# A change to a kernel

A Trainium2 kernel in raw Bass. Each change is traced through the code before it is run; then its result is given, and at the end why.

## The kernel

This version passes the check below. Parts that the changes do not touch are left out, as marked.

~~~python
from contextlib import ExitStack
import concourse.bass as bass
from concourse import mybir
F32 = mybir.dt.float32
BF16 = mybir.dt.bfloat16
U32 = mybir.dt.uint32
I32 = mybir.dt.int32
ALU = mybir.AluOpType
ACT = mybir.ActivationFunctionType
AX = mybir.AxisListType
P = 128
B, S, D = 16, 256, 128
H, HD = 16, 8
HH = H // 2
BLK = S // P
JOBS = 2 * B
E, F = 8, 512
# ... lines 18 to 27 left out
ROW = 2 * D + 4
TOKEN_AT = 2 * D
REGION = TOK + P
TILES = TOK // P + E - 1
NOWHERE = 1 << 20
def layer_of(job):
    return 0 if job < B else 1
# ... lines 35 to 40 left out
        for par in range(2):
# ... lines 42 to 45 left out
        for par in range(2):
# ... lines 47 to 58 left out
def hold(eng, sem, value):
    eng.wait_ge(sem, value)
    if not isinstance(value, int):
        eng.sem_inc(HOLDS[eng.engine], 1)
def is_job(k):
    return 0 <= k < JOBS
def seq_postln_kernel(nc, x, Wq, Wk, Wv, Wo, bo, ln1_g, ln1_b, ln2_g, ln2_b, wq, bq, wk, bk, wv, bv,
                      wo, bo1, gate_w, gate_b, w1, b1, w2, b2, out):
    with ExitStack() as ctx:
        def sb(name, shape, dt=F32):
            return ctx.enter_context(nc.sbuf_tensor(name, shape, dt))
        def psum(name, shape):
            return ctx.enter_context(nc.psum_tensor(name, shape, F32))
        def sem(name):
            return ctx.enter_context(nc.semaphore(name))
        parts_dram = nc.dram_tensor("parts_dram", [2, 2 * TERMS, HD, H, S], BF16).ap()
        x1_dram = nc.dram_tensor("x1_dram", [B, S, D], F32).ap()
        rows_dram = nc.dram_tensor("rows_dram", [E * REGION + P, ROW], F32).ap()
# ... lines 77 to 80 left out
        below_b = sb("below_b", [P, P], BF16)
        ones_b = sb("ones_b", [P, P], BF16)
# ... lines 83 to 90 left out
        ln2_all = sb("ln2_all", [P, 2, D])
        gate_w_sb = sb("gate_w_sb", [P, E])
        gate_b_all = sb("gate_b_all", [P, E])
        rev = sb("rev", [P, E])
        expert_no = sb("expert_no", [P, E])
        region_at = sb("region_at", [P, E])
# ... lines 97 to 104 left out
        xin = sb("xin", [P, 2, BLK, D])
        xres = sb("xres", [P, 2, BLK, D])
        xhat = sb("xhat", [P, BLK, D])
# ... lines 108 to 113 left out
        negmax = sb("negmax", [P, 2, HH, BLK])
        m_rest = sb("m_rest", [P, HH * BLK])
        m_parts = sb("m_parts", [P, TERMS, HH * BLK], BF16)
        m_rows = sb("m_rows", [TERMS * HH * BLK, 2, P], BF16)
        probs = sb("probs", [P, 2, UNITS[1], 512])
        oT = sb("oT", [P, 2, S])
        rden = sb("rden", [P, 2, BLK, HH])
        o = sb("o", [P, BLK, D])
        ooT = sb("ooT", [P, S])
        xb = sb("xb", [P, BLK, D])
        y = sb("y", [P, BLK, D])
        st_in = sb("st_in", [P, BLK, 6])
        mv_in = sb("mv_in", [P, BLK, 2])
        ve_in = sb("ve_in", [P, BLK])
        rstd_in = sb("rstd_in", [P, BLK])
        st_y = sb("st_y", [P, BLK, 6])
        mv_y = sb("mv_y", [P, BLK, 2])
        ve_y = sb("ve_y", [P, BLK])
        rstd_y = sb("rstd_y", [P, BLK])
        yn = sb("yn", [P, 2, BLK, D])
        yg = sb("yg", [P, BLK, D])
        rows = sb("rows", [P, 2, BLK, ROW])
        token_no = sb("token_no", [P, BLK])
        part_no = sb("part_no", [P, 1])
        hnT = sb("hnT", [P, S])
        logits = sb("logits", [P, BLK, E])
# ... lines 140 to 150 stand in the diff
        pad_u = sb("pad_u", [P, E], U32)
        count_i = sb("count_i", [P, E], I32)
        tiles_f = sb("tiles_f", [P, E])
# ... lines 154 to 165 left out
        tT = sb("tT", [P, 3, D])
# ... lines 167 to 176 left out
        ps_acc = [psum(f"ps_acc{b}", [P, 512]) for b in range(2)]
        ps_mv = psum("ps_mv", [P, 512])
        ps_x = psum("ps_x", [P, 512])
# ... lines 180 to 188 left out
        x1_out = [sem(f"x1_out{p}") for p in range(2)]
        rows_out = [sem(f"rows_out{p}") for p in range(2)]
# ... lines 191 to 207 left out
        x_turned = sem("x_turned")
# ... lines 209 to 228 left out
        y_rstd = sem("y_rstd")
        y_normed = sem("y_normed")
        in_stats = sem("in_stats")
        in_moments = sem("in_moments")
        in_var = sem("in_var")
        in_rstd = sem("in_rstd")
        xhat_ready = sem("xhat_ready")
        y_gained = sem("y_gained")
        rows_ready = sem("rows_ready")
        hn_turned = sem("hn_turned")
        hnT_ready = sem("hnT_ready")
        gated = sem("gated")
        logits_read = sem("logits_read")
        route_step = sem("route_step")
# ... lines 243 to 248 stand in the diff
        t_turned = sem("t_turned")
        tT_ready = sem("tT_ready")
        mid_scored = sem("mid_scored")
# ... lines 252 to 257 left out
        z_moments = sem("z_moments")
        z_var = sem("z_var")
        z_rstd = sem("z_rstd")
# ... lines 261 to 268 stand in the diff
        block = ctx.enter_context(nc.Block())
        @block.sync
        def _(sp):
            def load_input(i, par, n, d):
                k, g, p = n + d, i + (par + d) // 2, (par + d) % 2
                if k >= 2:
                    hold(sp, x_turned, 2 * i + par + d - 1)
                if layer_of(k) == 0:
                    src = x[2 * g + p]
                else:
                    hold(sp, x1_out[p], 16 * (g - B // 2 + 1))
                    src = x1_dram[2 * g + p - B]
                sp.dma_start(xin[:, p], src.rearrange("(b p) f -> p b f", p=P)).then_inc(xin_in[p], 16)
# ... lines 282 to 298 left out
            def load_ops(i, par, n, d, hf):
# ... lines 300 to 306 left out
                heads = slice(hf * HH, (hf + 1) * HH)
# ... lines 308 to 320 left out
            def store_x1(i, par, n):
                g, p = i + (par - 1) // 2, (par - 1) % 2
                hold(sp, y_normed, 2 * i + par)
                sp.dma_start(x1_dram[2 * g + p].rearrange("(b p) f -> p b f", p=P), yn[:, p]).then_inc(x1_out[p], 16)
# ... lines 325 to 330 left out
            for t, v in enumerate((bq, bk)):
                sp.dma_start(bqk[:, t:t + 1], v.unsqueeze(1)).then_inc(consts_in, 16)
            for t, v in enumerate((ln1_g, ln1_b)):
                sp.dma_start(ln1[:, t:t + 1], v.unsqueeze(1)).then_inc(consts_in, 16)
            sp.dma_start(bv_all[:], bv.partition_broadcast(P)).then_inc(consts_in, 16)
            for t, v in enumerate((ln2_g, ln2_b)):
                sp.dma_start(ln2_all[:, t], v.partition_broadcast(P)).then_inc(consts_in, 16)
            sp.dma_start(gate_w_sb[:], gate_w).then_inc(consts_in, 16)
            sp.dma_start(gate_b_all[:], gate_b.partition_broadcast(P)).then_inc(consts_in, 16)
# ... lines 340 to 360 left out
        def _(pe):
            def max_unit(i, par, n, hf, u):
# ... lines 363 to 390 left out
                last.then_inc(max_scored, 1)
            def exp_unit(i, par, n, hf, u):
# ... lines 393 to 412 left out
                last.then_inc(exp_scored, 1)
            def probs_v(i, par, n, d, hf, g):
# ... lines 415 to 429 left out
                for w in range(4):
# ... lines 431 to 437 left out
                    last = nc.tensor.matmul(ps_acc[hf][32 * w:32 * w + 32, q0:S], v_aug[:, p, kb, h, :], rhs,
                                            start=(g == 0), stop=(g == 3), skip_group_check=True)
                if g == 3:
                    last.then_inc(pv_done, 1)
            def turn_max(i, par, n, d, hf):
# ... lines 443 to 448 left out
                nc.tensor.matmul(ps_mv[0:TERMS * HH * BLK, 0:P], m_parts[:].rearrange("p t h -> p (t h)"), ident_b[:],
                                 start=True, stop=True, skip_group_check=True).then_inc(m_turned, 1)
            def score_v(i, par, n):
# ... lines 452 to 456 left out
                for blk in range(BLK):
                    last = nc.tensor.matmul(ps_mv[:, blk * P:(blk + 1) * P], xT[:, p, blk * P:(blk + 1) * P],
                                            w_in[:, layer_of(k), 2], start=True, stop=True, skip_group_check=True)
                last.then_inc(v_scored, 1)
            def turn_x(i, par, n):
# ... lines 462 to 466 left out
                else:
                    pe.wait_ge(xhat_ready, job - B + 1)
# ... lines 469 to 471 left out
                if is_job(n - 2) and layer_of(n - 2) == 1:
                    pe.wait_ge(logits_read, job - 5 - B + 1)
                for blk in range(BLK):
                    last = nc.tensor.transpose(ps_x[:, blk * P:(blk + 1) * P], src[:, blk, :], ident[:])
                last.then_inc(x_turned, 1)
            def score_qk(i, par, n):
                k, p = n + 3, (par + 3) % 2
                pe.wait_ge(xT_ready, 2 * i + par + 4)
                for t in range(2):
                    last = nc.tensor.matmul(ps_x[:, t * S:(t + 1) * S], w_in[:, layer_of(k), t], xT[:, p],
                                            start=(t == 0), stop=(t == 1), skip_group_check=True)
                last.then_inc(qk_scored, 1)
            def turn_o(i, par, n, d, hf):
                job = 2 * i + par + d
                pe.wait_ge(acc_copied, 2 * job + hf + 1)
                for blk in range(BLK):
                    last = nc.tensor.transpose(ps_acc[hf][:, blk * P:(blk + 1) * P], oT[:, hf, blk * P:(blk + 1) * P], ident[:])
                last.then_inc(o_turned, 1)
            def turn_oo(i, par, n):
                pe.wait_ge(o_ready, 2 * (2 * i + par))
                for blk in range(BLK):
                    last = nc.tensor.transpose(ps_acc[1][:, blk * P:(blk + 1) * P], o[:, blk, :], ident[:])
                last.then_inc(oo_turned, 1)
            def project(i, par, n):
                pe.wait_ge(ooT_ready, 2 * i + par)
                for blk in range(BLK):
                    last = nc.tensor.matmul(ps_acc[1][:, blk * P:(blk + 1) * P], ooT[:, blk * P:(blk + 1) * P],
                                            w_out[:, layer_of(n - 1)], start=True, stop=True, skip_group_check=True)
                last.then_inc(projected, 1)
            def turn_hn(i, par, n):
                pe.wait_ge(rows_ready, 2 * i + par - 1 - B)
                if is_job(n + 2):
                    pe.wait_ge(qk_rested, 2 * i + par + 3)
                if n - 3 >= B:
                    pe.wait_ge(slots_ready, 2 * i + par - 2 - B)
                for blk in range(BLK):
                    last = nc.tensor.transpose(ps_x[:, blk * P:(blk + 1) * P], rows[:, par, blk, 0:D], ident[:])
                last.then_inc(hn_turned, 1)
            def gate(i, par, n):
                pe.wait_ge(hnT_ready, 2 * i + par - 1 - B)
                for blk in range(BLK):
                    last = nc.tensor.matmul(ps_x[:, blk * E:(blk + 1) * E], hnT[:, blk * P:(blk + 1) * P], gate_w_sb[:],
                                            start=True, stop=True, skip_group_check=True)
                last.then_inc(gated, 1)
            def rank(i, par, n):
# ... lines 517 to 526 stand in the diff
                units = max(UNITS[layer_of(k)] for k in (n, n + 1) if is_job(k)) if is_job(n) or is_job(n + 1) else 8
                for u in range(units):
                    if is_job(n + 1) and u < UNITS[layer_of(n + 1)]:
# ... lines 530 to 560 left out
                    if u == 5 and hf == 0 and is_job(n - 1):
                        project(i, par, n)
                    if u == 4 and hf == 1 and is_job(n + 3):
# ... lines 564 to 570 stand in the diff
                step(i, par, n, 1)
            run_slots(pe, slot)
            pe.wait_ge(plan_ready, 1)
            pe.wait_ge(experts_in, 16 * 2 * E)
            pe.wait_ge(bias_rows_in, 16 * 2 * TERMS)
            def turn_t(i, t):
# ... lines 577 to 579 left out
                nc.tensor.transpose(ps_x[:, 0:P], trow[:, t % 6, 0:D], ident[:]).then_inc(t_turned, 1)
            def mid_t(i, t, number):
                e = pe.value_load(tile_e_i[0:1, bass.ds(number, 1)], min_val=0, max_val=E - 1)
# ... lines 583 to 586 left out
                nc.tensor.matmul(bank[:], ones_b[0:TERMS, :], b1_parts[:, bass.ds(e * F, F)], start=True, stop=False,
                                 skip_group_check=True)
                nc.tensor.matmul(bank[:], tT[:, t % 3], w1_sb[:, bass.ds(e * F, F)], start=False, stop=True,
                                 skip_group_check=True).then_inc(mid_scored, 1)
            def turn_mid(i, t):
# ... lines 592 to 595 left out
                for c in range(FC):
                    last = nc.tensor.transpose(bank[:, c * P:(c + 1) * P], mid[:, t % 3, c * P:(c + 1) * P], ident[:])
                last.then_inc(mid_turned, 1)
            def y_t(i, t, number):
# ... lines 600 to 603 left out
                nc.tensor.matmul(ps_mv[:, 0:D], ones_b[0:TERMS, :], b2_parts[:, bass.ds(e * D, D)], start=True, stop=False,
                                 skip_group_check=True)
                for c in range(FC):
                    last = nc.tensor.matmul(ps_mv[:, 0:D], midT[:, t % 3, c * P:(c + 1) * P],
                                            w2_sb[:, bass.ds(e * F + c * D, D)], start=False, stop=(c == FC - 1),
                                            skip_group_check=True)
                last.then_inc(y_scored, 1)
# ... lines 611 to 622 left out
        def _(act):
# ... lines 624 to 638 left out
            def copy_xT(i, par, n):
                k, p = n + 3, (par + 3) % 2
                job = 2 * i + par + 3
                act.wait_ge(x_turned, job + 1)
                if k >= 2:
                    act.wait_ge(v_scored, job - 1)
                if layer_of(k) == 0:
                    ins = nc.scalar.activation(xT[:, p], ps_x[:, 0:S], ACT.Copy)
                else:
                    ins = nc.scalar.activation(xT[:, p], ps_x[:, 0:S], ACT.Identity, bias=ln1[:, 1:2], scale=ln1[:, 0:1])
                ins.then_inc(xT_ready, 1)
            def first_qk(i, par, n):
# ... lines 651 to 660 left out
                ins.then_inc(qk_first, 1)
# ... lines 662 to 665 left out
            def copy_acc(i, par, n, d, hf):
# ... lines 667 to 671 left out
                nc.scalar.activation(oT[:, hf], ps_acc[hf][:, 0:S], ACT.Copy).then_inc(acc_copied, 1)
            def copy_ooT(i, par, n):
# ... lines 674 to 676 left out
                nc.scalar.activation(ooT[:], ps_acc[1][:, 0:S], ACT.Copy).then_inc(ooT_ready, 1)
            def copy_hnT(i, par, n):
                act.wait_ge(hn_turned, 2 * i + par - 1 - B)
                if n - 3 >= B:
                    act.wait_ge(gated, 2 * i + par - 2 - B)
                nc.scalar.activation(hnT[:], ps_x[:, 0:S], ACT.Copy).then_inc(hnT_ready, 1)
# ... lines 683 to 716 left out
            def copy_tT(i, t):
# ... lines 718 to 720 left out
                nc.scalar.activation(tT[:, t % 3], ps_x[:, 0:P], ACT.Copy).then_inc(tT_ready, 1)
# ... lines 722 to 734 left out
        def _(dve):
            def reduce_unit(i, par, n, hf, u):
# ... lines 737 to 743 left out
                if l == 1 or u < 4:
                    blk = u // 4 if l == 1 else 1
                    h = 2 * (u % 4)
                    dst, src = negmax[:, hf, h:h + 2, blk], ps_max[u % 2][:].rearrange("p (a s) -> p a s", a=2)
                else:
                    h = 4 * (u - 4)
                    dst, src = negmax[:, hf, h:h + 4, 0], ps_max[u % 2][:].rearrange("p (a s) -> p a s", a=4)
                nc.vector.tensor_reduce(dst, src, AX.X, ALU.max, negate=True).then_inc(max_reduced, 1)
            def rest_qk(i, par, n):
                k, p = n + 3, (par + 3) % 2
                job = 2 * i + par + 3
                dve.wait_ge(qk_first, job + 1)
                if k >= 1:
                    dve.wait_ge(qk_split, job)
                if layer_of(k) == 0:
                    ins = nc.vector.tensor_tensor(rest[:], ps_x[:].rearrange("p (t s) -> p t s", t=2), parts[:, p, 0:6:5],
                                                  ALU.subtract)
                else:
                    for t in range(2):
                        ins = nc.vector.scalar_tensor_tensor(out=rest[:, t], in0=ps_x[:, t * S:(t + 1) * S],
                                                             scalar=bqk[:, t:t + 1], in1=parts[:, p, 5 * t],
                                                             op0=ALU.add, op1=ALU.subtract)
                ins.then_inc(qk_rested, 1)
            def copy_v(i, par, n):
                k, p = n + 1, (par + 1) % 2
                job = 2 * i + par + 1
                dve.wait_ge(v_scored, job + 1)
                if k >= 2:
                    dve.wait_ge(pv_done, 2 * (job - 1))
                for blk in range(BLK):
                    src = ps_mv[:, blk * P:(blk + 1) * P].rearrange("p (w a d) -> p w a d", w=HH, a=2)
                    for a in range(2):
                        dst = v_aug[:, p, blk, a:H:2, 16 * a:16 * a + HD]
                        if layer_of(k) == 0:
                            ins = nc.vector.tensor_copy(dst, src[:, :, a])
                        else:
                            ins = nc.vector.tensor_tensor(dst, src[:, :, a],
# ... lines 781 to 792 stand in the diff
                nc.vector.tensor_tensor(o[:, :, hf * HH * HD:(hf + 1) * HH * HD].rearrange("p b (h c) -> p b h c", h=HH),
                                        heads[:, :, :, 0:HD],
                                        rden[:, hf].unsqueeze(3).to_broadcast([P, BLK, HH, HD]),
                                        ALU.mult).then_inc(o_ready, 1)
            def add_residual(i, par, n):
                job = 2 * i + par - 1
# ... lines 799 to 806 stand in the diff
            def y_statistics(i, par, n):
                job = 2 * i + par - 1
                dve.wait_ge(y_ready, job + 1)
                if n >= 2:
                    dve.wait_ge(y_moments, job)
# ... lines 812 to 832 stand in the diff
                ins.then_inc(y_normed, 1)
            def input_statistics(i, par, n):
                k, p = n + 3, (par + 3) % 2
                job = 2 * i + par + 3 - B
                dve.wait_ge(xin_in[p], 16 * (i + (par + 3) // 2 + 1))
                if k > B:
                    dve.wait_ge(in_moments, job)
# ... lines 840 to 903 stand in the diff
            nc.vector.memset(v_aug[:], 0.0).then_inc(zeros_ready, 1)
            dve.wait_ge(zeros_ready, 1)
            for a in range(2):
                ins = nc.vector.memset(v_aug[:, :, :, a:H:2, 16 * a + HD:16 * a + HD + 1].rearrange("p j b h c -> p (j b) h c"), 1.0)
            ins.then_inc(zeros_ready, 1)
            dve.wait_ge(biases_in, 32)
            step_no = 0
            for src, dst in ((b1_in, b1_bf), (b2_in, b2_bf)):
                for t in range(TERMS):
                    nc.vector.tensor_copy(dst[:, t], src[:, t]).then_inc(bias_split, 1)
                    step_no += 1
                    dve.wait_ge(bias_split, step_no)
                    if t < TERMS - 1:
                        nc.vector.tensor_tensor(src[:, t + 1], src[:, t], dst[:, t], ALU.subtract).then_inc(bias_split, 1)
# ... lines 918 to 947 stand in the diff
            dve.wait_ge(consts_in, 16 * N_CONSTS)
            run_slots(dve, slot)
            plan = [0]
            def chained(ins):
                ins.then_inc(plan_step, 1)
                plan[0] += 1
# ... lines 954 to 962 stand in the diff
            chained(nc.vector.tensor_copy(ends[:, 0], count_i[:]))
            for t, by in enumerate((1, 2, 4)):
                nc.vector.tensor_copy(ends[:, t + 1, 0:by], ends[:, t, 0:by])
                chained(nc.vector.tensor_tensor(ends[:, t + 1, by:E], ends[:, t, by:E], ends[:, t, 0:E - by], ALU.add))
            chained(nc.vector.tensor_tensor(starts[:], ends[:, 3], ends[:, 0], ALU.subtract))
            ends_b = ends[:, 3].unsqueeze(1).to_broadcast(per_tile)
            starts_b = starts[:].unsqueeze(1).to_broadcast(per_tile)
            nc.vector.tensor_tensor(past[:], tile_no[:], ends_b, ALU.is_ge)
            chained(nc.vector.tensor_tensor(mine[:], tile_no[:], starts_b, ALU.is_ge))
            nc.vector.tensor_tensor(row_terms[:], tile_no[:], starts_b, ALU.subtract)
            chained(nc.vector.tensor_tensor(mine[:], mine[:], past[:], ALU.subtract))
            chained(nc.vector.tensor_scalar(row_terms[:], row_terms[:], float(P), None, ALU.mult))
            chained(nc.vector.tensor_tensor(row_terms[:], row_terms[:], region_at[:].unsqueeze(1).to_broadcast(per_tile), ALU.add))
            nc.vector.tensor_copy(over[:], past[:, :, E - 1])
            chained(nc.vector.tensor_tensor(row_terms[:], row_terms[:], mine[:], ALU.mult))
            nc.vector.tensor_reduce(tile_row[:], row_terms[:], AX.X, ALU.add)
            chained(nc.vector.tensor_tensor(mine[:], mine[:], expert_no[:].unsqueeze(1).to_broadcast(per_tile), ALU.mult))
# ... lines 980 to 990 left out
            def add_t(i, t):
# ... lines 992 to 995 left out
                nc.vector.tensor_tensor(z[:, r], ps_mv[:, 0:D], trow[:, t % 6, D:2 * D], ALU.add).then_inc(z_ready, 1)
# ... lines 997 to 1000 left out
            def out_t(i, t):
# ... lines 1002 to 1005 left out
                nc.vector.tensor_scalar(zout[:, r], z[:, r], zmv[:, r, 0:1], zrstd[:, r:r + 1],
                                        ALU.subtract, ALU.mult).then_inc(z_out, 1)
# ... lines 1008 to 1016 left out
        def _(pool):
# ... lines 1018 to 1028 left out
            def split_max(i, par, n, d, hf):
# ... lines 1030 to 1039 left out
                nc.gpsimd.tensor_tensor(m_rest[:], src, m_parts[:, 0], ALU.subtract).then_inc(m_step, 1)
# ... lines 1041 to 1043 left out
                nc.gpsimd.tensor_tensor(m_parts[:, 2], m_rest[:], m_parts[:, 1], ALU.subtract).then_inc(m_split, 1)
            def third_qk(i, par, n):
                p = (par + 2) % 2
                hold(pool, qk_second, 2 * i + par + 3)
                nc.gpsimd.tensor_tensor(parts[:, p, 2:4], rest[:], parts[:, p, 1:5:3], ALU.subtract).then_inc(qk_split, 1)
            def add_bias(i, par, n):
                hold(pool, xres_in[par], 16 * (i + 1))
                if n >= 1:
                    hold(pool, y_ready, 2 * i + par)
                nc.gpsimd.tensor_tensor(xb[:], xres[:, par], bo_all[:, layer_of(n)].unsqueeze(1).to_broadcast([P, BLK, D]),
                                        ALU.add).then_inc(xb_ready, 1)
# ... lines 1055 to 1069 stand in the diff
                hold(pool, y_ready, job + B + 1)
                if n - 3 >= B:
# ... lines 1072 to 1090 stand in the diff
                n_const[0] += 1
                hold(pool, consts_ready, n_const[0])
            made(nc.gpsimd.memset(ones_b[:], 1.0))
            made(nc.gpsimd.affine_select(out=ident_b[:], in_=ones_b[:], compare_op=ALU.is_equal, fill=0.0, base=0,
                                         pattern=[[1, P]], channel_multiplier=-1))
            made(nc.gpsimd.tensor_copy(ident[:], ident_b[:]))
            made(nc.gpsimd.affine_select(out=below_b[:], in_=ones_b[:], compare_op=ALU.is_gt, fill=0.0, base=0,
                                         pattern=[[1, P]], channel_multiplier=-1))
            made(nc.gpsimd.tensor_scalar(causal_b[:], below_b[:], MASKED, None, ALU.mult))
            made(nc.gpsimd.memset(zero_rows[:], 0.0))
            made(nc.gpsimd.memset(minus_half[:], -0.5))
# ... lines 1102 to 1108 stand in the diff
            made(nc.gpsimd.memset(pad_rows[:], 0.0))
            made(nc.gpsimd.iota(pad_rows[:, TOKEN_AT:TOKEN_AT + 1].bitcast(I32), [[0, 1]], base=NOWHERE, channel_multiplier=0))
            assert n_const[0] == CONST_STEPS
            nc.gpsimd.dma_start(b1_in[:, 0], b1.rearrange("e (c f) -> (e c) f", f=P)).then_inc(biases_in, 16)
            nc.gpsimd.dma_start(b2_in[:, 0], b2).then_inc(biases_in, 16)
            nc.gpsimd.dma_start(rows_dram[E * REGION:E * REGION + P], pad_rows[:]).then_inc(tail_out, 16)
            zero_fill = nc.gpsimd.to_reg(0.0)
            for r in range(2):
                nc.gpsimd.memset(rows[:, r, :, TOKEN_AT:ROW], 0.0)
            hold(pool, consts_in, 16 * N_CONSTS)
            def step(i, par, n, hf):
                for u in range(8):
# ... lines 1121 to 1123 left out
                        if hf == 1 and is_job(n + 1):
                            split_max(i, par, n, 1, 0)
                    if u == 1 and hf == 0 and is_job(n + 2):
# ... lines 1127 to 1141 stand in the diff
                    hold(pool, bias_split, 10)
                    for t in range(TERMS):
                        nc.gpsimd.dma_start(b1_parts[t:t + 1, :], b1_bf[:, t]).then_inc(bias_rows_in, 16)
                        nc.gpsimd.dma_start(b2_parts[t:t + 1, :], b2_bf[:, t]).then_inc(bias_rows_in, 16)
# ... lines 1146 to 1151 stand in the diff
                nc.gpsimd.indirect_dma_start(
                    out=rows_dram, out_offset=bass.IndirectOffsetOnAxis(ap=pad_u[:, e:e + 1], axis=0),
                    in_=pad_rows[:], in_offset=None).then_inc(pads_out, 16)
            def deviation_t(i, t):
                r = t % 3
                hold(pool, z_moments, 6 * i + t + 1)
                nc.gpsimd.tensor_scalar(zve[:, r:r + 1], zmv[:, r, 1:2], EPS, None, ALU.add).then_inc(z_var, 1)
                hold(pool, z_var, 6 * i + t + 1)
                nc.gpsimd.tensor_tensor(zrstd[:, r:r + 1], zve[:, r:r + 1], minus_half[:, 0:1], ALU.pow).then_inc(z_rstd, 1)
            def scatter_t(i, t):
                r = t % 3
                hold(pool, z_out, 6 * i + t + 1)
                nc.gpsimd.indirect_dma_start(
                    out=out_rows, out_offset=bass.IndirectOffsetOnAxis(ap=trow[:, t % 6, TOKEN_AT:TOKEN_AT + 1].bitcast(U32), axis=0),
                    in_=zout[:, r], in_offset=None, bounds_check=TOK - 1, oob_is_err=False).then_inc(out_out[r], 16)
# ... lines 1167 to 1173 left out
        def _(sp):
# ... lines 1175 to 1179 left out
            def load_t(i, t):
# ... lines 1181 to 1183 left out
                sp.dma_start(trow[:, t % 6], rows_dram[bass.ds(at_row, P)]).then_inc(trow_in[t % 6], 16)
# ... lines 1185 to 1211 left out
~~~

## The check

Each version is built for the chip and then run in the instruction-level simulator with its race detector on. The run must end, and the outputs must be finite and agree with the reference within bounds. A version can fail by a data race, a semaphore race, a deadlock, NaN or inf, wrong values, a read of memory that it has not written, or a refusal by the build. The simulator fills memory that was never written with NaN and refuses most reads of bytes that still belong to an earlier tile. The race detector takes semaphore waits and drains, with what follows from them, as order. Queue order serves between TensorE's matmuls and transposes, except in the row-tile case below; on another engine it does not order a compute instruction's write after an earlier compute instruction's read, whatever the distance. It also counts as data races, when nothing orders them, two engines on one PSUM bank and 32-partition quadrant, reads included; two matmuls from different row tiles of one tiling mode into one bank and quadrant; and two Pool instructions in which different Q7 cores both read or both write the same 16 partitions, the cores being counted from each operand's start partition. A wait on an engine's compute instruction covers its earlier compute instructions. Most reads of SBUF or PSUM bytes last written under another tensor's name are refused, padding included.

## Change 1, to the kernel above

~~~diff
--- before.py
+++ after.py
@@ -140,11 +140,9 @@
         top = sb("top", [P, BLK])
         is_top = sb("is_top", [P, BLK, E])
         first = sb("first", [P, BLK])
-        onehot = sb("onehot", [P, BLK, E])
         onehot_b = sb("onehot_b", [P, BLK, E], BF16)
-        base = sb("base", [P, 3, E])
+        base = sb("base", [P, E])
         at = sb("at", [P, BLK, E])
-        slot_f = sb("slot_f", [P, BLK])
         slot_u = sb("slot_u", [P, 2, BLK], U32)
         pad_rows = sb("pad_rows", [P, ROW])
         pad_at = sb("pad_at", [P, E])
@@ -243,6 +241,7 @@
         onehot_ready = sem("onehot_ready")
         ranked = sem("ranked")
         rank_step = sem("rank_step")
+        base_moved = sem("base_moved")
         slots_ready = sem("slots_ready")
         plan_step = sem("plan_step")
         plan_ready = sem("plan_ready")
@@ -261,8 +260,8 @@
         z_out = sem("z_out")
         for e in (nc.vector, nc.gpsimd, nc.sync):
             HOLDS[e.engine] = sem(f"holds{len(HOLDS) % 3}")
-        ROUTE_STEPS = 4
-        RANK_STEPS = 5
+        ROUTE_STEPS = 3
+        RANK_STEPS = 2
         N_CONSTS = 8 + 2 + 2 + 3 + 2 + 2
         CONST_STEPS = 16
         PLAN_STEPS = 17
@@ -517,10 +516,13 @@
                 pe.wait_ge(onehot_ready, 2 * i + par - 1 - B)
                 if is_job(n + 3):
                     pe.wait_ge(qk_rested, 2 * i + par + 4)
-                rhs = onehot_b[:].rearrange("p b e -> p (b e)")
-                nc.tensor.matmul(ps_x[:, 0:BLK * E], below_b[:], rhs, start=True, stop=True, skip_group_check=True)
-                nc.tensor.matmul(ps_x[:, BLK * E:2 * BLK * E], ones_b[:], rhs, start=True, stop=True,
-                                 skip_group_check=True).then_inc(ranked, 1)
+                nc.tensor.matmul(ps_x[:, 0:BLK * E], below_b[:], onehot_b[:].rearrange("p b e -> p (b e)"),
+                                 start=True, stop=False, skip_group_check=True)
+                nc.tensor.matmul(ps_x[:, E:BLK * E], ones_b[:], onehot_b[:, 0], start=False, stop=True, skip_group_check=True)
+                for blk in range(BLK):
+                    last = nc.tensor.matmul(ps_x[:, BLK * E:(BLK + 1) * E], ones_b[:], onehot_b[:, blk],
+                                            start=(blk == 0), stop=(blk == BLK - 1), skip_group_check=True)
+                last.then_inc(ranked, 1)
             pe.wait_ge(consts_in, 16 * N_CONSTS)
             pe.wait_ge(consts_ready, CONST_STEPS)
             def step(i, par, n, hf):
@@ -564,7 +566,7 @@
                         score_qk(i, par, n)
                     if u == 6 and hf == 0 and is_job(n - 2) and layer_of(n - 2) == 1:
                         gate(i, par, n)
-                    if u == 7 and hf == 1 and is_job(n - 2) and layer_of(n - 2) == 1:
+                    if u == 5 and hf == 1 and is_job(n - 2) and layer_of(n - 2) == 1:
                         rank(i, par, n)
             def slot(i, par, n):
                 step(i, par, n, 0)
@@ -781,12 +783,15 @@
                                                           bv_all[:].rearrange("p (w a d) -> p w a d", w=HH, a=2)[:, :, a],
                                                           ALU.add)
                 ins.then_inc(v_ready, 1)
-            def normalise_o(i, par, n, d, hf):
-                k = n + d
+            def invert_denominators(i, par, n, d, hf):
                 job = 2 * i + par + d
                 dve.wait_ge(o_turned, 2 * job + hf + 1)
                 heads = ps_acc[hf][:, 0:S].rearrange("p (b h c) -> p b h c", b=BLK, h=HH)
                 nc.vector.reciprocal(rden[:, hf], heads[:, :, :, HD]).then_inc(den_inverted, 1)
+            def scale_o(i, par, n, d, hf):
+                k = n + d
+                job = 2 * i + par + d
+                heads = ps_acc[hf][:, 0:S].rearrange("p (b h c) -> p b h c", b=BLK, h=HH)
                 dve.wait_ge(den_inverted, 2 * job + hf + 1)
                 if hf == 0 and k >= 1:
                     dve.wait_ge(oo_turned, job)
@@ -799,8 +804,9 @@
                 dve.wait_ge(projected, job + 1)
                 dve.wait_ge(xb_ready, job + 1)
                 if n >= 2:
-                    dve.wait_ge(y_normed, job)
-                    if layer_of(n - 2) == 1:
+                    if layer_of(n - 2) == 0:
+                        dve.wait_ge(y_normed, job)
+                    else:
                         dve.wait_ge(y_gained, job - B)
                 nc.vector.tensor_tensor(y[:], ps_acc[1][:, 0:S].rearrange("p (b f) -> p b f", b=BLK), xb[:],
                                         ALU.add).then_inc(y_ready, 1)
@@ -812,21 +818,17 @@
                 for blk in range(BLK):
                     ins = nc.vector.bn_stats(st_y[:, blk], y[:, blk])
                 ins.then_inc(y_stats, 1)
-                if n >= 2:
-                    dve.wait_ge(y_normed, job)
+            def y_mean_var(i, par, n):
+                job = 2 * i + par - 1
                 hold(dve, y_stats, job + 1)
                 for blk in range(BLK):
                     ins = nc.vector.bn_aggr(mv_y[:, blk], st_y[:, blk])
                 ins.then_inc(y_moments, 1)
             def normalise_y(i, par, n):
                 g, p = i + (par - 1) // 2, (par - 1) % 2
-                job = 2 * i + par - 1
-                dve.wait_ge(y_rstd, job + 1)
+                dve.wait_ge(y_rstd, 2 * i + par)
                 if n >= 3:
-                    if layer_of(n - 3) == 0:
-                        dve.wait_ge(x1_out[p], 16 * g)
-                    else:
-                        dve.wait_ge(y_gained, job - 1 - B)
+                    dve.wait_ge(x1_out[p], 16 * g)
                 for blk in range(BLK):
                     ins = nc.vector.tensor_scalar(yn[:, p, blk], y[:, blk], mv_y[:, blk, 0:1], rstd_y[:, blk:blk + 1],
                                                   ALU.subtract, ALU.mult)
@@ -840,64 +842,59 @@
                 for blk in range(BLK):
                     ins = nc.vector.bn_stats(st_in[:, blk], xin[:, p, blk])
                 ins.then_inc(in_stats, 1)
+            def input_mean_var(i, par, n):
+                k = n + 3
+                job = 2 * i + par + 3 - B
                 if k > B:
                     dve.wait_ge(xhat_ready, job)
                 hold(dve, in_stats, job + 1)
                 for blk in range(BLK):
                     ins = nc.vector.bn_aggr(mv_in[:, blk], st_in[:, blk])
                 ins.then_inc(in_moments, 1)
-            def normalise_input(i, par, n):
-                k, p = n + 3, (par + 3) % 2
-                job = 2 * i + par + 3
-                dve.wait_ge(in_rstd, job - B + 1)
-                if k > B:
-                    dve.wait_ge(x_turned, job)
-                for blk in range(BLK):
-                    ins = nc.vector.tensor_scalar(xhat[:, blk], xin[:, p, blk], mv_in[:, blk, 0:1], rstd_in[:, blk:blk + 1],
-                                                  ALU.subtract, ALU.mult)
-                ins.then_inc(xhat_ready, 1)
-            def route(i, par, n):
+            def route(i, par, n, step):
                 job = 2 * i + par - 2 - B
-                steps = ROUTE_STEPS * job
-                dve.wait_ge(gated, job + 1)
-                nc.vector.tensor_tensor(logits[:], ps_x[:, 0:BLK * E].rearrange("p (b e) -> p b e", b=BLK),
-                                        gate_b_all[:].unsqueeze(1).to_broadcast([P, BLK, E]), ALU.add).then_inc(logits_read, 1)
-                dve.wait_ge(logits_read, job + 1)
-                nc.vector.tensor_reduce(top[:], logits[:], AX.X, ALU.max).then_inc(route_step, 1)
-                dve.wait_ge(route_step, steps + 1)
-                nc.vector.tensor_tensor(is_top[:], logits[:], top[:].unsqueeze(2).to_broadcast([P, BLK, E]),
-                                        ALU.is_equal).then_inc(route_step, 1)
-                dve.wait_ge(route_step, steps + 2)
-                nc.vector.tensor_tensor(is_top[:], is_top[:], rev[:].unsqueeze(1).to_broadcast([P, BLK, E]),
-                                        ALU.mult).then_inc(route_step, 1)
-                dve.wait_ge(route_step, steps + 3)
-                nc.vector.tensor_reduce(first[:], is_top[:], AX.X, ALU.max).then_inc(route_step, 1)
-                dve.wait_ge(route_step, steps + 4)
-                for dst in (onehot, onehot_b):
-                    ins = nc.vector.tensor_tensor(dst[:], rev[:].unsqueeze(1).to_broadcast([P, BLK, E]),
-                                                  first[:].unsqueeze(2).to_broadcast([P, BLK, E]), ALU.is_equal)
-                ins.then_inc(onehot_ready, 1)
-            def place(i, par, n):
+                if step == 0:
+                    dve.wait_ge(gated, job + 1)
+                    if n - 3 >= B:
+                        dve.wait_ge(route_step, ROUTE_STEPS * job)
+                    nc.vector.tensor_tensor(logits[:], ps_x[:, 0:BLK * E].rearrange("p (b e) -> p b e", b=BLK),
+                                            gate_b_all[:].unsqueeze(1).to_broadcast([P, BLK, E]), ALU.add).then_inc(logits_read, 1)
+                    return
+                if step == 1:
+                    dve.wait_ge(logits_read, job + 1)
+                    ins = nc.vector.tensor_reduce(top[:], logits[:], AX.X, ALU.max)
+                else:
+                    dve.wait_ge(route_step, ROUTE_STEPS * job + step - 1)
+                if step == 2:
+                    for blk in range(BLK):
+                        ins = nc.vector.scalar_tensor_tensor(out=is_top[:, blk], in0=logits[:, blk], scalar=top[:, blk:blk + 1],
+                                                             in1=rev[:], op0=ALU.is_equal, op1=ALU.mult)
+                if step == 3:
+                    ins = nc.vector.tensor_reduce(first[:], is_top[:], AX.X, ALU.max)
+                if step < 4:
+                    ins.then_inc(route_step, 1)
+                else:
+                    if n - 3 >= B:
+                        dve.wait_ge(rank_step, RANK_STEPS * job)
+                    nc.vector.tensor_tensor(onehot_b[:], rev[:].unsqueeze(1).to_broadcast([P, BLK, E]),
+                                            first[:].unsqueeze(2).to_broadcast([P, BLK, E]), ALU.is_equal).then_inc(onehot_ready, 1)
+            def place(i, par, n, step):
                 job = 2 * i + par - 2 - B
-                steps = RANK_STEPS * job
-                ranks = ps_x[:, 0:BLK * E].rearrange("p (b e) -> p b e", b=BLK)
-                counts = ps_x[:, BLK * E:2 * BLK * E].rearrange("p (b e) -> p b e", b=BLK)
-                dve.wait_ge(ranked, job + 1)
-                nc.vector.tensor_tensor(base[:, 1], base[:, 0], counts[:, 0], ALU.add).then_inc(rank_step, 1)
-                dve.wait_ge(rank_step, steps + 1)
-                nc.vector.tensor_tensor(base[:, 2], base[:, 1], counts[:, 1], ALU.add)
-                nc.vector.tensor_tensor(at[:], ranks, base[:, 0:2], ALU.add).then_inc(rank_step, 1)
-                dve.wait_ge(rank_step, steps + 2)
-                nc.vector.tensor_copy(base[:, 0], base[:, 2])
-                nc.vector.tensor_tensor(at[:], at[:], onehot[:], ALU.mult).then_inc(rank_step, 1)
-                dve.wait_ge(rank_step, steps + 3)
-                nc.vector.tensor_reduce(slot_f[:], at[:], AX.X, ALU.add).then_inc(rank_step, 1)
-                dve.wait_ge(rank_step, steps + 4)
-                if n - 4 >= B:
-                    dve.wait_ge(rows_out[par], 32 * (i - B // 2 - 1))
-                nc.vector.tensor_copy(slot_u[:, par], slot_f[:]).then_inc(rank_step, 1)
-                dve.wait_ge(rank_step, steps + 5)
-                nc.vector.tensor_copy(at[:, 0, 0:2], slot_f[:]).then_inc(slots_ready, 1)
+                if step == 0:
+                    dve.wait_ge(ranked, job + 1)
+                    if n - 3 >= B:
+                        dve.wait_ge(base_moved, job)
+                    nc.vector.tensor_tensor(at[:], ps_x[:, 0:BLK * E].rearrange("p (b e) -> p b e", b=BLK),
+                                            base[:].unsqueeze(1).to_broadcast([P, BLK, E]), ALU.add).then_inc(rank_step, 1)
+                    nc.vector.tensor_tensor(base[:], base[:], ps_x[:, BLK * E:(BLK + 1) * E], ALU.add).then_inc(base_moved, 1)
+                if step == 1:
+                    dve.wait_ge(rank_step, RANK_STEPS * job + 1)
+                    nc.vector.tensor_tensor(at[:], at[:], onehot_b[:], ALU.mult).then_inc(rank_step, 1)
+                if step == 2:
+                    dve.wait_ge(rank_step, RANK_STEPS * job + 2)
+                    if n - 4 >= B:
+                        dve.wait_ge(rows_out[par], 32 * (i - B // 2 - 1))
+                    nc.vector.tensor_reduce(slot_u[:, par], at[:], AX.X, ALU.add).then_inc(slots_ready, 1)
             for r in range(4):
                 for t, pair_of_bf16 in enumerate((0, 0x3F803F80)):
                     nc.vector.memset(qk_ops[:, r, t].rearrange("p h s -> p (h s)").bitcast(U32), pair_of_bf16)
@@ -918,30 +915,44 @@
                         step_no += 1
                         dve.wait_ge(bias_split, step_no)
             def step(i, par, n, hf):
+                routed = is_job(n - 2) and layer_of(n - 2) == 1
                 for u in range(8):
+                    if u in (6, 7) and hf == 1 and routed:
+                        place(i, par, n, u - 6)
                     if is_job(n + 1) and u < UNITS[layer_of(n + 1)]:
                         reduce_unit(i, par, n, hf, u)
-                    if u == 0 and hf == 1 and is_job(n - 1):
-                        add_residual(i, par, n)
-                        y_statistics(i, par, n)
-                    if u == 0 and hf == 1 and is_job(n + 3) and layer_of(n + 3) == 1:
-                        normalise_input(i, par, n)
-                    if u == 2 and hf == 0 and is_job(n - 1):
-                        normalise_o(i, par, n, -1, 1)
-                    if u == 3 and hf == 0 and is_job(n + 1):
-                        copy_v(i, par, n)
-                    if u == 3 and hf == 1 and is_job(n):
-                        normalise_o(i, par, n, 0, 0)
-                    if u == 5 and hf == 1 and is_job(n - 1):
-                        normalise_y(i, par, n)
-                    if u == 5 and hf == 0 and is_job(n + 3) and layer_of(n + 3) == 1:
-                        input_statistics(i, par, n)
-                    if u == 4 and hf == 1 and is_job(n + 3):
-                        rest_qk(i, par, n)
-                    if u == 7 and hf == 0 and is_job(n - 2) and layer_of(n - 2) == 1:
-                        route(i, par, n)
-                    if u == 7 and hf == 1 and is_job(n - 2) and layer_of(n - 2) == 1:
-                        place(i, par, n)
+                    if hf == 0:
+                        if u == 2 and is_job(n - 1):
+                            invert_denominators(i, par, n, -1, 1)
+                        if u == 3 and is_job(n - 1):
+                            scale_o(i, par, n, -1, 1)
+                        if u == 3 and is_job(n + 1):
+                            copy_v(i, par, n)
+                        if u == 4 and is_job(n + 3) and layer_of(n + 3) == 1:
+                            input_statistics(i, par, n)
+                        if u == 5 and is_job(n + 3) and layer_of(n + 3) == 1:
+                            input_mean_var(i, par, n)
+                        if u == 7 and routed:
+                            route(i, par, n, 0)
+                    else:
+                        if u == 0 and is_job(n - 1):
+                            add_residual(i, par, n)
+                        if u == 1 and is_job(n - 1):
+                            y_statistics(i, par, n)
+                        if u == 2 and is_job(n - 1):
+                            y_mean_var(i, par, n)
+                        if u == 3 and is_job(n):
+                            invert_denominators(i, par, n, 0, 0)
+                        if u == 4 and is_job(n + 3):
+                            rest_qk(i, par, n)
+                        if u == 4 and is_job(n):
+                            scale_o(i, par, n, 0, 0)
+                        if u == 5 and is_job(n - 1) and layer_of(n - 1) == 0:
+                            normalise_y(i, par, n)
+                        if u < 4 and routed:
+                            route(i, par, n, u + 1)
+                        if u == 7 and routed:
+                            place(i, par, n, 2)
             def slot(i, par, n):
                 step(i, par, n, 0)
                 step(i, par, n, 1)
@@ -954,9 +965,9 @@
                 dve.wait_ge(plan_step, plan[0])
             dve.wait_ge(slots_ready, B)
             per_tile = [P, TILES, E]
-            chained(nc.vector.tensor_scalar(pad_at[:], base[:, 0], part_no[:], None, ALU.add))
+            chained(nc.vector.tensor_scalar(pad_at[:], base[:], part_no[:], None, ALU.add))
             chained(nc.vector.tensor_copy(pad_u[:], pad_at[:]))
-            chained(nc.vector.tensor_tensor(tiles_f[:], base[:, 0], region_at[:], ALU.subtract))
+            chained(nc.vector.tensor_tensor(tiles_f[:], base[:], region_at[:], ALU.subtract))
             chained(nc.vector.tensor_scalar(tiles_f[:], tiles_f[:], float(P - 1), None, ALU.add))
             chained(nc.vector.tensor_copy(count_i[:], tiles_f[:]))
             chained(nc.vector.tensor_scalar(count_i[:], count_i[:], 7, None, ALU.arith_shift_right))
@@ -1055,15 +1066,25 @@
             def y_deviation(i, par, n):
                 job = 2 * i + par - 1
                 hold(pool, y_moments, job + 1)
+                if n - 2 >= B:
+                    hold(pool, rows_ready, job - B)
                 nc.gpsimd.tensor_scalar(ve_y[:], mv_y[:, :, 1], EPS, None, ALU.add).then_inc(y_var, 1)
                 hold(pool, y_var, job + 1)
                 nc.gpsimd.tensor_tensor(rstd_y[:], ve_y[:], minus_half[:], ALU.pow).then_inc(y_rstd, 1)
-            def input_deviation(i, par, n):
+            def normalise_input(i, par, n):
                 job = 2 * i + par + 3 - B
                 hold(pool, in_moments, job + 1)
                 nc.gpsimd.tensor_scalar(ve_in[:], mv_in[:, :, 1], EPS, None, ALU.add).then_inc(in_var, 1)
                 hold(pool, in_var, job + 1)
                 nc.gpsimd.tensor_tensor(rstd_in[:], ve_in[:], minus_half[:], ALU.pow).then_inc(in_rstd, 1)
+                hold(pool, in_rstd, job + 1)
+                if n + 3 > B:
+                    hold(pool, x_turned, job + B)
+                p = (par + 3) % 2
+                for blk in range(BLK):
+                    ins = nc.gpsimd.tensor_scalar(xhat[:, blk], xin[:, p, blk], mv_in[:, blk, 0:1], rstd_in[:, blk:blk + 1],
+                                                  ALU.subtract, ALU.mult)
+                ins.then_inc(xhat_ready, 1)
             def make_rows(i, par, n):
                 g, p = i + (par - 1) // 2, (par - 1) % 2
                 job = 2 * i + par - 1 - B
@@ -1072,19 +1093,24 @@
                     hold(pool, rows_out[p], 32 * (g - B // 2))
                 nc.gpsimd.tensor_tensor(rows[:, p, :, D:2 * D], y[:], xres[:, p], ALU.add)
                 nc.gpsimd.tensor_copy(rows[:, p, :, TOKEN_AT].bitcast(I32), token_no[:])
-                hold(pool, y_normed, job + B + 1)
-                nc.gpsimd.tensor_tensor(yg[:], yn[:, p], ln2_all[:, 0].unsqueeze(1).to_broadcast([P, BLK, D]),
-                                        ALU.mult).then_inc(y_gained, 1)
+                for blk in range(BLK):
+                    ins = nc.gpsimd.scalar_tensor_tensor(out=yg[:, blk], in0=y[:, blk], scalar=mv_y[:, blk, 0:1],
+                                                         in1=ln2_all[:, 0], op0=ALU.subtract, op1=ALU.mult)
+                ins.then_inc(y_gained, 1)
                 hold(pool, y_gained, job + 1)
                 nc.gpsimd.tensor_scalar(token_no[:], token_no[:], float(S), None, ALU.add)
-                nc.gpsimd.tensor_tensor(rows[:, p, :, 0:D], yg[:], ln2_all[:, 1].unsqueeze(1).to_broadcast([P, BLK, D]),
-                                        ALU.add).then_inc(rows_ready, 1)
+                hold(pool, y_rstd, job + B + 1)
+                for blk in range(BLK):
+                    ins = nc.gpsimd.scalar_tensor_tensor(out=rows[:, p, blk, 0:D], in0=yg[:, blk], scalar=rstd_y[:, blk:blk + 1],
+                                                         in1=ln2_all[:, 1], op0=ALU.mult, op1=ALU.add)
+                ins.then_inc(rows_ready, 1)
             def scatter_rows(i, par, n):
-                hold(pool, slots_ready, 2 * i + par - 1 - B)
+                p = (par - 3) % 2
+                hold(pool, slots_ready, 2 * i + par - 2 - B)
                 for blk in range(BLK):
                     nc.gpsimd.indirect_dma_start(
-                        out=rows_dram, out_offset=bass.IndirectOffsetOnAxis(ap=slot_u[:, par, blk:blk + 1], axis=0),
-                        in_=rows[:, par, blk, :], in_offset=None).then_inc(rows_out[par], 16)
+                        out=rows_dram, out_offset=bass.IndirectOffsetOnAxis(ap=slot_u[:, p, blk:blk + 1], axis=0),
+                        in_=rows[:, p, blk, :], in_offset=None).then_inc(rows_out[p], 16)
             n_const = [0]
             def made(ins):
                 ins.then_inc(consts_ready, 1)
@@ -1102,7 +1128,7 @@
             made(nc.gpsimd.iota(rev[:], [[-1, E]], base=E, channel_multiplier=0, allow_small_or_imprecise_dtypes=True))
             made(nc.gpsimd.iota(expert_no[:], [[1, E]], base=0, channel_multiplier=0, allow_small_or_imprecise_dtypes=True))
             made(nc.gpsimd.iota(region_at[:], [[REGION, E]], base=0, channel_multiplier=0, allow_small_or_imprecise_dtypes=True))
-            made(nc.gpsimd.tensor_copy(base[:, 0], region_at[:]))
+            made(nc.gpsimd.tensor_copy(base[:], region_at[:]))
             made(nc.gpsimd.iota(token_no[:], [[P, BLK]], base=0, channel_multiplier=1, allow_small_or_imprecise_dtypes=True))
             made(nc.gpsimd.tensor_copy(part_no[:], token_no[:, 0:1]))
             made(nc.gpsimd.iota(tile_no[:], [[1, TILES], [0, E]], base=0, channel_multiplier=0, allow_small_or_imprecise_dtypes=True))
@@ -1127,15 +1153,15 @@
                         third_qk(i, par, n)
                     if is_job(n) and layer_of(n) == 0 and u < UNITS[0]:
                         mask_unit(i, par, n, hf, u)
-                    if u == 0 and hf == 1 and is_job(n - 1):
+                    if u == 2 and hf == 1 and is_job(n - 1):
                         y_deviation(i, par, n)
-                    if u == 2 and hf == 1 and is_job(n):
+                    if u == 3 and hf == 1 and is_job(n):
                         add_bias(i, par, n)
                     if u == 4 and hf == 1 and is_job(n - 1) and layer_of(n - 1) == 1:
                         make_rows(i, par, n)
-                    if u == 5 and hf == 0 and is_job(n + 3) and layer_of(n + 3) == 1:
-                        input_deviation(i, par, n)
-                    if u == 7 and hf == 1 and is_job(n - 2) and layer_of(n - 2) == 1:
+                    if u == 6 and hf == 0 and is_job(n + 3) and layer_of(n + 3) == 1:
+                        normalise_input(i, par, n)
+                    if u == 2 and hf == 0 and is_job(n - 3) and layer_of(n - 3) == 1:
                         scatter_rows(i, par, n)
             def slot(i, par, n):
                 if n == -2:
@@ -1146,6 +1172,7 @@
                 step(i, par, n, 0)
                 step(i, par, n, 1)
             run_slots(pool, slot)
+            scatter_rows((JOBS + 2) // 2, 0, JOBS + 2)
             hold(pool, plan_ready, 1)
             hold(pool, tail_out, 16)
             for e in range(E):
~~~

### Trace

1. Inventory in diff order.
 - Buffers: `onehot` and `slot_f` are removed; `base` goes from [P,3,E] to [P,E].
 - Semaphores and constants: `base_moved` is added; ROUTE_STEPS is 3 and RANK_STEPS is 2.
 - PE `rank`: four matmuls into `ps_x` columns 0:16 and 16:24, called at u=5 instead of u=7.
 - DVE: `normalise_o` is split in two. `add_residual` has changed waits. `y_statistics` is split. `normalise_y` runs for layer 0 only. The input statistics are split. `route` and `place` become stepped, and the `step` schedule is rewritten.
 - Plan: it reads `base[:]`.
 - Pool: `y_deviation` gains a hold, `normalise_input` moves here, `make_rows` uses `scalar_tensor_tensor`, and `scatter_rows` moves to job n-3 with a tail call. `base` is initialised whole.

2. `rank` arithmetic. BLK=2 and E=8. The first matmul, start=True, writes columns 0:16. The second, start=False, adds onto 8:16 where the bits are set, giving block 1 the counts of block 0. The third, start=True, clears the bank's bits but not its data, so 0:16 keeps its values, and it writes 16:24. The fourth adds the block 1 counts there. The Trainium skill's PSUM page says that `first_mm` clears bits and not data, and nothing later adds onto 0:16. The values are right.

3. `rank` timing. It waits `onehot_ready >= 2i+par-1-B`, met by `route` step 4 at u=3, hf=1. It also waits `qk_rested >= 2i+par+4`, met by `rest_qk` at u=4. DVE issues both before `place` step 0 at u=6, so no cycle appears. For job 16 (n=18) the onehot target is 18-1-16=1.

4. `route` counts. Steps 1, 2 and 3 each increment `route_step`. Steps 2, 3 and 4 wait for 3·job+1, +2 and +3. `logits` is rewritten after `route_step >= 3·job`, which covers the is_top read. `onehot_b` is rewritten after `rank_step >= 2·job`, and that increment follows the DVE multiply and, through `ranked`, the PE reads. `first` is reused only after `gated`, which follows the previous rank and its `onehot_ready` wait. These counts agree.

5. `place` step 0, first trip, n=18, job 0. The lines are:
 - `dve.wait_ge(ranked, job + 1)`, that is ranked >= 1.
 - n-3=15 is below B, so there is no `base_moved` wait. `base` was initialised under `consts_ready` steps.
 - `tensor_tensor(at[:], ps_x..., base[:].unsqueeze(1)...)`, which reads `base` on all partitions and increments `rank_step` to 1.
 - Immediately `tensor_tensor(base[:], base[:], ps_x[:, 16:24], ALU.add)`, which writes the same 32 bytes per partition and increments `base_moved`.
 Is the write ordered after the first instruction's read? The wait for `rank_step >= 1` comes only in `place` step 1, after the write. The waits ahead of the pair were met before the read was issued. Under the check, a non-TensorE queue does not order a compute instruction's write after an earlier compute instruction's read. Nothing orders this pair.

6. Could `base_moved` close it? Its wait, `dve.wait_ge(base_moved, job)`, stands before the read of the next job. It orders the previous write before this read, not this read before the write that follows. At n=19, job=1, it waits for 1 and then the same unordered pair repeats. The last trip, job 15 at n=33, is alike. The removed code had the three-slot `base`, and `tensor_copy(base[:, 0], base[:, 2])` stood after `dve.wait_ge(rank_step, steps + 2)`, the increment of the reading instruction. That wait is gone from in front of the write. The suspicion holds: a write-after-read race on `base`.

7. `place` steps 1 and 2. Step 1 waits 2·job+1 and step 2 waits 2·job+2, matching RANK_STEPS=2. `at` is overwritten for the next job after `ranked`, whose PE chain passed `turn_hn`'s `slots_ready` wait. The final reduce writes U32 from F32 with add. Whether the builder's accumulation check objects to a 32-bit integer output is shown nowhere, so it stays a smaller doubt. The values are whole numbers under 2^24.

8. `scatter_rows` at n handles job n-3 with p=(par-3)%2 and waits `slots_ready >= 2i+par-2-B`. For n=19 the target is 1, job 16, which is done in slot 18. The tail call has n=34, i=17 and target 16=B, serving job 31. `place` at job n-2 waits `rows_out[par] >= 32·(i-B//2-1)`. At n=20, i=10, that is 32, and job 16 was scattered in slot 19. `make_rows` at n=19 has g-B//2=1 and needs 32, issued at u=2, hf=0 of that slot. No hang.

9. `y` and `mv_y` reuse. In layer 1 `add_residual` waits `y_gained >= job-B`; at n=18, job=17, that is 1. `y_gained` follows both Pool reads of `y` and the read of `mv_y`. In layer 0 it waits `y_normed`. `rstd_y` is rewritten after `rows_ready >= job-B`. These are closed.

10. `normalise_input` on Pool: `in_rstd` is held before use, `x_turned >= job+B` precedes rewriting `xhat`, and `input_mean_var` waits `xhat_ready >= job` before replacing `mv_in`. All operands are in SBUF. In `make_rows`, `token_no` is rewritten after the `y_gained` hold, which covers its earlier reader.

11. Weighing. The layer-0 pipeline and the new counts trace clean, so the run should reach slot 18. There two adjacent Vector instructions read and then write `base` with no wait, on every schedule. The U32 reduce is the only competing doubt, at build time. The forecast is that the race detector reports a data race on `base`.

Verdict before the run: it fails with a data race (chance of passing: 6 in 100).

### Result

The version was refused by the build.

~~~text
ValueError: Not accumulating in float32! This might be a precision bug. Fix or silence `with nc.allow_low_precision(reason=...):`
  line 44, in run_slots: slot(n // 2, n % 2, n)
  line 958, in slot: step(i, par, n, 1)
  line 955, in step: place(i, par, n, 2)
  line 897, in place: nc.vector.tensor_reduce(slot_u[:, par], at[:], AX.X, ALU.add).then_inc(slots_ready, 1)
~~~

## Trying a fix

The message names line 897, `nc.vector.tensor_reduce(slot_u[:, par], at[:], AX.X, ALU.add)` in `place` step 2. `slot_u` is U32, so the sum is not accumulated in float32. Step 7 left this open as a doubt. The change set it off by deleting `slot_f`, which took the sum before `tensor_copy` converted it. This repair supplies a float32 destination, then a waited conversion. The added increment makes RANK_STEPS 3. No other printed add reduction has an integer output. The build stopped before the race check, so step 5's finding also stands: `base` is overwritten with no wait after its reader. Moving the update into step 1, behind `rank_step`, orders it.

~~~diff
--- before.py
+++ after.py
@@ -144,4 +144,5 @@
         base = sb("base", [P, E])
         at = sb("at", [P, BLK, E])
+        slot_f = sb("slot_f", [P, BLK])
         slot_u = sb("slot_u", [P, 2, BLK], U32)
         pad_rows = sb("pad_rows", [P, ROW])
@@ -262,5 +263,5 @@
             HOLDS[e.engine] = sem(f"holds{len(HOLDS) % 3}")
         ROUTE_STEPS = 3
-        RANK_STEPS = 2
+        RANK_STEPS = 3
         N_CONSTS = 8 + 2 + 2 + 3 + 2 + 2
         CONST_STEPS = 16
@@ -887,13 +888,15 @@
                     nc.vector.tensor_tensor(at[:], ps_x[:, 0:BLK * E].rearrange("p (b e) -> p b e", b=BLK),
                                             base[:].unsqueeze(1).to_broadcast([P, BLK, E]), ALU.add).then_inc(rank_step, 1)
-                    nc.vector.tensor_tensor(base[:], base[:], ps_x[:, BLK * E:(BLK + 1) * E], ALU.add).then_inc(base_moved, 1)
                 if step == 1:
                     dve.wait_ge(rank_step, RANK_STEPS * job + 1)
+                    nc.vector.tensor_tensor(base[:], base[:], ps_x[:, BLK * E:(BLK + 1) * E], ALU.add).then_inc(base_moved, 1)
                     nc.vector.tensor_tensor(at[:], at[:], onehot_b[:], ALU.mult).then_inc(rank_step, 1)
                 if step == 2:
                     dve.wait_ge(rank_step, RANK_STEPS * job + 2)
+                    nc.vector.tensor_reduce(slot_f[:], at[:], AX.X, ALU.add).then_inc(rank_step, 1)
+                    dve.wait_ge(rank_step, RANK_STEPS * job + 3)
                     if n - 4 >= B:
                         dve.wait_ge(rows_out[par], 32 * (i - B // 2 - 1))
-                    nc.vector.tensor_reduce(slot_u[:, par], at[:], AX.X, ALU.add).then_inc(slots_ready, 1)
+                    nc.vector.tensor_copy(slot_u[:, par], slot_f[:]).then_inc(slots_ready, 1)
             for r in range(4):
                 for t, pair_of_bf16 in enumerate((0, 0x3F803F80)):
~~~

The reduction now ends in float32, and each job makes three `rank_step` increments, matching its waits. `slots_ready` follows the conversion and covers the moved `base` update, so `turn_hn` still protects `ps_x`, `at` and `slot_f` before the next job. The restored tile takes 8 bytes per partition, less than `base` and `onehot` gave up. The main risk is the Pool code, not yet built when the message came, with its new `scalar_tensor_tensor` calls, or an order resting on left-out lines. Passing is likelier than not. Chance of passing: 73 in 100.

The patched version was refused by the build.

~~~text
ValueError: I-10365: Engine Pool is invalid for TensorScalarPtr instruction. Must be DVE. A scalar_tensor_tensor runs only on the Vector engine (DVE), and the compiler refuses the program. Use nc.vector.scalar_tensor_tensor
  line 44, in run_slots: slot(n // 2, n % 2, n)
  line 1176, in slot: step(i, par, n, 1)
  line 1164, in step: make_rows(i, par, n)
  line 1100, in make_rows: ins = nc.gpsimd.scalar_tensor_tensor(out=yg[:, blk], in0=y[:, blk], scalar=mv_y[:, blk, 0:1],
~~~

### A second try, on top of the first

The first fault is gone: `place` now builds through its Vector code, and a fault it hid shows. Whether the `base` race is cured is not yet shown, since nothing was simulated. Line 1100 in `make_rows` issues `nc.gpsimd.scalar_tensor_tensor`, which the message allows only on DVE. The change set this off when it replaced the shared `yn` and the two Pool `tensor_tensor` calls. The write to `rows[:, p, blk, 0:D]` below repeats the slip. This repair supplies forms that Pool accepts: a two-scalar `tensor_scalar`, as in `normalise_input`, then the removed multiply and add. The three instructions depend on each other, so a wait, here on one more semaphore, or an explicit drain is needed between multiply and add. Keeping them on Pool leaves the Vector schedule and its waits alone.

~~~diff
--- before.py
+++ after.py
@@ -234,4 +234,5 @@
         xhat_ready = sem("xhat_ready")
         y_gained = sem("y_gained")
+        y_scaled = sem("y_scaled")
         rows_ready = sem("rows_ready")
         hn_turned = sem("hn_turned")
@@ -1097,15 +1098,16 @@
                 nc.gpsimd.tensor_tensor(rows[:, p, :, D:2 * D], y[:], xres[:, p], ALU.add)
                 nc.gpsimd.tensor_copy(rows[:, p, :, TOKEN_AT].bitcast(I32), token_no[:])
-                for blk in range(BLK):
-                    ins = nc.gpsimd.scalar_tensor_tensor(out=yg[:, blk], in0=y[:, blk], scalar=mv_y[:, blk, 0:1],
-                                                         in1=ln2_all[:, 0], op0=ALU.subtract, op1=ALU.mult)
+                hold(pool, y_rstd, job + B + 1)
+                for blk in range(BLK):
+                    ins = nc.gpsimd.tensor_scalar(yg[:, blk], y[:, blk], mv_y[:, blk, 0:1], rstd_y[:, blk:blk + 1],
+                                                  ALU.subtract, ALU.mult)
                 ins.then_inc(y_gained, 1)
                 hold(pool, y_gained, job + 1)
                 nc.gpsimd.tensor_scalar(token_no[:], token_no[:], float(S), None, ALU.add)
-                hold(pool, y_rstd, job + B + 1)
-                for blk in range(BLK):
-                    ins = nc.gpsimd.scalar_tensor_tensor(out=rows[:, p, blk, 0:D], in0=yg[:, blk], scalar=rstd_y[:, blk:blk + 1],
-                                                         in1=ln2_all[:, 1], op0=ALU.mult, op1=ALU.add)
-                ins.then_inc(rows_ready, 1)
+                nc.gpsimd.tensor_tensor(rows[:, p, :, 0:D], yg[:], ln2_all[:, 0].unsqueeze(1).to_broadcast([P, BLK, D]),
+                                        ALU.mult).then_inc(y_scaled, 1)
+                hold(pool, y_scaled, job + 1)
+                nc.gpsimd.tensor_tensor(rows[:, p, :, 0:D], rows[:, p, :, 0:D],
+                                        ln2_all[:, 1].unsqueeze(1).to_broadcast([P, BLK, D]), ALU.add).then_inc(rows_ready, 1)
             def scatter_rows(i, par, n):
                 p = (par - 3) % 2
~~~

The two-scalar `tensor_scalar` and the add already occur on Pool in the kernel, and the multiply did before the change. `y_gained` now follows the only normalising read of `y`, `mv_y` and `rstd_y`; `rows_ready` still follows every read of `yg`. `y_scaled` rises once a job and is awaited at `job + 1`. One extra semaphore and one extra hold are the new load. The remaining risk lies in what never ran: the `base` cure, the new scatter order, and left-out waits. A pass is likely. Chance of passing: 77 in 100.

The patched version passed the check.

The run confirms that the patched version builds and passes; it was not run on a chip. The patch cures both refusals for the check. No run tested the moved `base` update alone, so that race is not proven. Two fusions are given up: the direct U32 reduction and the fused Pool forms; `y_gained` now waits for `y_rstd`. The sentence "No other printed add reduction has an integer output" rests on the left-out declaration of `tile_row`; the first kernel builds with that same reduction, so the rule does not object to it.

## Why change 1 failed

Two build rules decide the case, both taken from the messages. The first asks that an add reduction accumulate in float32, and it goes by type: four-byte width and whole-number values do not satisfy it. Before the change, an F32 destination protected this line, and the conversion was a separate copy. In both forms the sum is sound by the code: after the multiply by the one-hot `onehot_b`, at most one of the E=8 terms is nonzero. The Trainium skill's VectorE page gives FP32 internal compute, exact for integers below 2^24. `TOK` is not printed, so the exact largest slot cannot be formed here.

The second rule ties an instruction to an engine: `scalar_tensor_tensor` is accepted on Vector alone. The removed Pool code kept to `tensor_tensor`, and the Vector engine did the normalising. Moving arithmetic to Pool and fusing it in one edit lost that protection. The first refusal hid this one because the Vector block is built before the Pool block.

On a chip. The build refuses this version, so no program exists and nothing reaches a chip.

The trace in hindsight. Step 7 reached the right line, then set the doubt aside because the builder's objection "is shown nowhere". The description of the check lists a refusal by the build as a way to fail, and the removed pair, an F32 reduction followed by a copy to U32, marked what the change had dropped. Step 11 then ranked a simulator finding above this doubt, although a build refusal comes before any simulation. Its words "the only competing doubt" are false, since the Pool form was a second build fault, and so are its forecast of a reported data race and its claim that the run should reach slot 18: the build stopped first.

Steps 5 and 6 describe a fault that no run showed. By the stated rule for queues other than TensorE's, a race on `base` is likely. The patched version puts the write in step 1, after `dve.wait_ge(rank_step, RANK_STEPS * job + 1)`, which waits on the reading instruction.

Step 10 traced waits and found that the operands lie in SBUF. It never asked whether Pool accepts `scalar_tensor_tensor`, and the second refusal came from there.

To carry over. When a change fuses a float32 add reduction with the conversion after it, check the reduction's output dtype against the builder's float32-accumulation rule, even for a 32-bit integer and exact values. When it moves or fuses work onto another engine, check that the engine accepts the instruction. Where a build refusal and a race would both hold, the refusal is what the check reports, since the build comes first.
